# A change to a kernel

A Trainium2 kernel in Tile. Each change is traced through the code before it is run; then its result is given, and at the end why.

## The kernel

This version passes the check below. Parts that the changes do not touch are left out, as marked.

~~~python
from contextlib import ExitStack
import concourse.bass as bass
import concourse.tile as tile
from concourse import mybir
from concourse.bass import ds
from concourse.masks import make_identity
from concourse._compat import with_exitstack
F32 = mybir.dt.float32
F32R = mybir.dt.float32r
BF16 = mybir.dt.bfloat16
I32 = mybir.dt.int32
I16 = mybir.dt.int16
AF = mybir.ActivationFunctionType
OP = mybir.AluOpType
AX = mybir.AxisListType
PSUM = bass.MemoryType.PSUM
DRAM = bass.MemoryType.DRAM
# ... lines 18 to 22 left out
J = 18
S = J * 128
# ... lines 25 to 32 left out
):
    pool = ctx.enter_context(tc.tile_pool(name="flag", bufs=1))
    flag = pool.tile([1, 1], I32, name="flag")
# ... lines 36 to 49 left out
):
    nc = tc.nc
    N, D = x.shape
    E = src.shape[0]
    H, C1 = a_src1.shape
    HC = H * C1
    C2 = W2.shape[1]
    P = 125
    NB = N // P
    F = E // P
    NK1, NK2 = D // 128, HC // 128
    R1, R2 = HC + 2 * H, C2 + 2
    GB = 4
    NG = (NB + GB - 1) // GB
    assert NB * P == N and F * P == E and E >= S and NB <= 128
    const = ctx.enter_context(tc.tile_pool(name="const", bufs=1))
    dram = ctx.enter_context(tc.tile_pool(name="dram", bufs=1, space=DRAM))
    table1 = dram.tile([N, HC], F32, name="table1")
    table2 = dram.tile([N, C2], F32, name="table2")
# ... lines 69 to 75 stand in the diff
    make_identity(nc, ident)
    ident_b = const.tile([128, 128], BF16, name="ident_b")
    nc.vector.tensor_copy(ident_b, ident)
    ones_r = const.tile([1, P], F32R, name="ones_r")
    nc.vector.tensor_scalar(ones_r, ident[0:1, :P], 0.0, 1.0, op0=OP.mult, op1=OP.add)
    eps = const.tile([128, 1], F32, name="eps")
    nc.vector.memset(eps, EPS)
    iota_i = const.tile([128, 128], I32, name="iota_i")
    nc.gpsimd.iota(iota_i, pattern=[[1, 128]], base=0, channel_multiplier=0)
    iota_f = const.tile([128, 128], F32, name="iota_f")
    nc.vector.tensor_copy(iota_f, iota_i)
    node_i = const.tile([128, NB], I32, name="node_i")
    nc.gpsimd.iota(node_i, pattern=[[P, NB]], base=0, channel_multiplier=1)
    node_f = const.tile([128, NB], F32, name="node_f")
    nc.vector.tensor_copy(node_f, node_i)
    starts = const.tile([1, NB], I32, name="starts")
# ... lines 92 to 98 stand in the diff
    asad2 = const.tile([P, NB, 2], F32, name="asad2")
    def bcast(vec, n, parts=P):
        return bass.AP(tensor=vec.tensor, offset=vec.offset, ap=[[0, parts], [1, n]])
    def rows(t, b):
        return t[b * P:(b + 1) * P, :]
    def by_chunk(vec, pool, n, name):
        t = pool.tile([128, n], F32, name=name)
        nc.sync.dma_start(t, vec.rearrange("(k p) -> p k", p=128))
        return t
    def parts_of(vec, n, pool, name):
        v = pool.tile([1, n], F32, name=name + "_f")
        nc.sync.dma_start(v, vec[None, :])
        r = pool.tile([1, 2, n], F32R, name=name + "_r")
        nc.vector.tensor_copy(r[:, 0, :], v)
        nc.vector.tensor_sub(r[:, 1, :], v, r[:, 0, :].bitcast(F32))
# ... lines 114 to 133 stand in the diff
            d_i = ep.tile([P, F + 1], I32, name="d_i")
            nc.sync.dma_start(d_i[:, :F], dst.rearrange("(p f) -> p f", f=F))
            nc.sync.dma_start(d_i[:P - 1, F:], dst.rearrange("(p f) -> p f", f=F)[1:, 0:1])
            nc.sync.dma_start(d_i[P - 1:, F:], dst[E - 1:E][None, :])
            s_i = ep.tile([P, F], I32, name="s_i")
            nc.sync.dma_start(s_i, src.rearrange("(p f) -> p f", f=F))
            d_f = ep.tile([P, F + 1], F32, name="d_f")
            nc.vector.tensor_copy(d_f, d_i)
            d16 = ep.tile([P, F], I16, name="d16")
            nc.vector.tensor_copy(d16, d_f[:, :F])
            nc.sync.dma_start(dst16_d.rearrange("(p f) -> p f", f=F), d16)
            cnt = ep.tile([P, NB + 1], F32, name="cnt")
            less = ep.tile([P, NB, F], BF16, name="less")
            nc.vector.tensor_tensor(less, d_f[:, None, :F].to_broadcast([P, NB, F]),
                                    base_f[:P, :, None].to_broadcast([P, NB, F]), OP.is_lt)
            nc.vector.tensor_reduce(cnt[:, :NB], less, axis=AX.X, op=OP.add)
            down = ep.tile([P, F], F32, name="down")
            nc.vector.tensor_tensor(down, d_f[:, :F], d_f[:, 1:], OP.is_gt)
            nc.vector.tensor_reduce(cnt[:, NB:], down, axis=AX.X, op=OP.add)
# ... lines 153 to 159 left out
            nc.vector.tensor_scalar(st_f, tot[:, :NB], float(E - S), None, op0=OP.min)
# ... lines 161 to 163 left out
            nc.vector.tensor_scalar(bad[:, NB - 1:NB], tot[:, NB - 1:NB], float(E - S), None, op0=OP.is_lt)
            nc.vector.tensor_sub(bad[:, :NB - 1], tot[:, 1:NB], tot[:, :NB - 1])
            nc.vector.tensor_scalar(bad[:, :NB - 1], bad[:, :NB - 1], float(S), None, op0=OP.is_gt)
            flag_f = ep.tile([1, 1], F32, name="flag_f")
            nc.vector.tensor_reduce(flag_f, bad, axis=AX.X, op=OP.max)
            nc.vector.tensor_copy(flag, flag_f)
            s_f = ep.tile([P, F], F32, name="s_f")
            nc.vector.tensor_copy(s_f, s_i)
            _, lo = divided(ep, s_f, [P, F], "sl")
# ... lines 173 to 183 stand in the diff
                wd = ep.tile([128, 128], I32, name="wd", bufs=2)
                ws = ep.tile([128, 128], I32, name="ws", bufs=2)
                for k in range(n):
                    st = start_of(b0 + k)
                    nc.sync.dma_start(wd[k * J:(k + 1) * J, :],
                                      dst[ds(st, S)].rearrange("(j p) -> j p", p=128))
# ... lines 190 to 195 stand in the diff
                    pt = pe.tile([128, 512], F32, name="pe")
                    nc.tensor.transpose(pt[:, :n * J], tf[:n * J, :], ident[:n * J, :n * J])
                    nc.vector.tensor_copy(to[:, b0 * J:(b0 + n) * J], pt[:, :n * J])
            nc.vector.tensor_tensor(rel_s.rearrange("p (b j) -> p b j", j=J),
                                    dst_s.rearrange("p (b j) -> p b j", j=J),
                                    base_f[:, :, None].to_broadcast([128, NB, J]), OP.subtract)
            nc.vector.tensor_copy(idx_s, src_s)
            q, _ = divided(ep, src_s, [128, NB * J], "sh")
            nc.vector.tensor_copy(hi_s, q)
            nc.vector.memset(keep, 0.0)
            nc.vector.tensor_tensor(keep[:NB, 1:S], k16[:, 1:], k16[:, :S - 1], OP.is_equal)
# ... lines 207 to 217 stand in the diff
            nc.sync.dma_start(ab, bcast(a, heads * cols, 128))
            for k in range(nk):
                t = tmp.tile([128, heads, cols], F32, name="at" + tags, tag=tags + "t")
                nc.gpsimd.tensor_tensor(t.rearrange("p h c -> p (h c)"), w[:, k, :heads * cols], ab, OP.mult)
# ... lines 222 to 238 stand in the diff
            tc.tile_pool(name="pd1", bufs=1, space=PSUM) as pp:
        w1 = wp.tile([128, NK1, R1], F32, name="w1")
        for k in range(NK1):
            nc.scalar.dma_start(w1[:, k, :HC], W1[k * 128:(k + 1) * 128, :])
        fold(dp, "f1", w1, NK1, H, C1, a_src1, a_dst1)
        f = R1 // 3
        hT = None
# ... lines 246 to 252 stand in the diff
            nc.sync.dma_start(xt, rows(x, b))
            mu, rstd = norm_stats(dp, xt, D)
            nc.vector.tensor_scalar(xt, xt, mu, rstd, op0=OP.subtract, op1=OP.mult)
            o = (b % GB) * P
            for k0 in range(0, NK1, 3):
                pt = pp.tile([128, 4, 128], F32, name="pt", bufs=2)
                for k in range(3):
                    nc.tensor.transpose(pt[:, k, :P], xt[:, (k0 + k) * 128:(k0 + k + 1) * 128], ident[:P, :P])
                nc.scalar.activation(hT[:, k0:k0 + 3, o:o + P], pt[:, :3, :P], AF.Relu)
            row = dp.tile([P, HC], F32, name="row")
            for i in range(3):
                pm = pp.tile([P, 512], F32, name="pm", bufs=4)
                for k in range(NK1):
                    nc.tensor.matmul(pm[:, :f], hT[:, k, o:o + P], w1[:, k, i * f:(i + 1) * f],
                                     start=(k == 0), stop=(k == NK1 - 1))
                n = min(f, HC - i * f)
                nc.scalar.activation(row[:, i * f:i * f + n], pm[:, :n], AF.Copy)
                if n < f:
                    nc.vector.tensor_copy(asad1[:, b, :], pm[:, n:f])
# ... lines 272 to 278 stand in the diff
        with tc.tile_pool(name="so", bufs=1) as so:
            own = so.tile([128, J, V, NB], F32, name="own")
            with tc.tile_pool(name="sb", bufs=2) as sb:
                part = sb.tile([P, 3, NB * V], BF16, name="part", bufs=1)
                rest = sb.tile([P, NB * V], F32, name="rest", bufs=1)
                flat = asad.rearrange("p b v -> p (b v)")
                nc.vector.tensor_copy(part[:, 0, :], flat)
                nc.vector.tensor_sub(rest, flat, part[:, 0, :])
                nc.vector.tensor_copy(part[:, 1, :], rest)
                nc.vector.tensor_sub(part[:, 2, :], rest, part[:, 1, :])
                tabs = sb.tile([P, 3, heads, NB], BF16, name="tabs", bufs=1)
                tabd = sb.tile([P, NB, 3, V], BF16, name="tabd", bufs=1)
                for i in range(3):
                    v = part[:, i, :].rearrange("p (b v) -> p b v", v=V)
                    nc.vector.tensor_copy(tabs[:, i], v[:, :, :heads].rearrange("p b h -> p h b"))
                    nc.vector.tensor_copy(tabd[:, :, i, :], v)
                for b in range(NB):
                    st = start_of(b)
                    bd = sb.tile([128, S], I16, name="bd", bufs=1)
                    nc.sync.dma_start(bd, dst16_d[ds(st, S)][None, :].to_broadcast([128, S]))
                    bs = sb.tile([128, S], I16, name="bs", bufs=1)
                    nc.sync.dma_start(bs, slo16_d[ds(st, S)][None, :].to_broadcast([128, S]))
                    ohd = sb.tile([128, S], BF16, name="ohd")
                    nc.vector.tensor_scalar(ohd, bd, node_f[:, b:b + 1], None, op0=OP.is_equal)
                    ohs = sb.tile([128, S], BF16, name="ohs")
                    nc.vector.tensor_scalar(ohs, bs, node_f[:, 0:1], None, op0=OP.is_equal)
                    ohh = sb.tile([128, J, NB], F32, name="ohh")
                    nc.vector.tensor_tensor(
                        ohh, iota_f[:, None, :NB].to_broadcast([128, J, NB]),
                        hi_s[:, b * J:(b + 1) * J, None].to_broadcast([128, J, NB]), OP.is_equal)
                    pick = sb.tile([128, J, heads, NB], F32, name="pick")
                    for j0 in range(0, J, G):
                        n = min(G, J - j0)
                        pq = pp.tile([128, 512], F32, name="pq", bufs=5)
# ... lines 313 to 317 left out
                        nc.vector.tensor_tensor(
                            pick[:, j0:j0 + n], q,
                            ohh[:, j0:j0 + n, None, :].to_broadcast([128, n, heads, NB]), OP.mult)
                    nc.vector.tensor_reduce(al[:, :, :, b], pick, axis=AX.X, op=OP.add)
                    pd = pp.tile([128, J, 3, V], F32, name="pd", bufs=1)
# ... lines 323 to 325 left out
                    nc.vector.tensor_reduce(own[:, :, :, b], pd.rearrange("p j t v -> p j v t"),
                                            axis=AX.X, op=OP.add)
# ... lines 328 to 330 left out
            with tc.tile_pool(name="sr", bufs=1) as sr:
                xs = sr.tile([R, S], F32, name="xs")
                fw = sr.tile([R, S], F32, name="fw")
                bw = sr.tile([R, S], F32, name="bw")
                eo = sr.tile([128, J, heads, NB], F32, name="eo")
                m = sr.tile([128, J, heads, NB], F32, name="m")
                s = sr.tile([128, J, heads, NB], F32, name="s")
                a_s, a_d = own[:, :, :heads, :], own[:, :, heads:, :]
                def to_rows(t):
                    for j0 in range(0, J, 4):
                        n = min(4, J - j0)
                        pq = pp.tile([128, 512], F32, name="pq", bufs=5)
# ... lines 343 to 345 left out
                        nc.scalar.activation(xs[:, j0 * 128:(j0 + n) * 128], pq[:R, :n * 128], AF.Copy)
                def to_slots(t, then):
                    for j0 in range(0, J, G):
                        n = min(G, J - j0)
                        pq = pp.tile([128, 512], F32, name="pq", bufs=5)
# ... lines 351 to 354 left out
                to_rows(al)
                nc.vector.tensor_tensor_scan(fw, pen[:R, 0:S], xs, 0.0, op0=OP.add, op1=OP.max)
                nc.vector.tensor_tensor_scan(bw[:, ::-1], pen[:R, 1:S + 1][:, ::-1], xs[:, ::-1], 0.0,
# ... lines 358 to 362 left out
                nc.vector.tensor_add(al, al, a_d)
                nc.vector.scalar_tensor_tensor(fl(al), fl(al), SLOPE, fl(al), op0=OP.mult, op1=OP.max)
                nc.vector.tensor_sub(al, al, m)
                nc.scalar.activation(al, al, AF.Exp)
                nc.vector.tensor_add(eo, a_s, a_d)
                nc.vector.scalar_tensor_tensor(fl(eo), fl(eo), SLOPE, fl(eo), op0=OP.mult, op1=OP.max)
                nc.vector.tensor_sub(eo, eo, m)
                nc.scalar.activation(eo, eo, AF.Exp)
                to_rows(al)
                nc.vector.tensor_tensor_scan(fw, keep[:R, 0:S], xs, 0.0, op0=OP.mult, op1=OP.add)
                nc.vector.tensor_tensor_scan(bw[:, ::-1], keep[:R, 1:S + 1][:, ::-1], xs[:, ::-1], 0.0,
                                             op0=OP.mult, op1=OP.add)
                nc.vector.tensor_add(fw, fw, bw)
                nc.vector.tensor_sub(fw, fw, xs)
                to_slots(fw, lambda js, p: nc.vector.tensor_add(s[:, js], p, eo[:, js]))
# ... lines 378 to 392 stand in the diff
        todo = iter(())
        for b in range(NB):
# ... lines 395 to 401 stand in the diff
                                     start=(k == 0), stop=False)
            for j in range(J):
                c = b * J + j
                g = gp.tile([128, width], F32R, name="g", bufs=ahead)
                gf = g.bitcast(F32)
# ... lines 407 to 414 stand in the diff
                        cs = slice(h * cols, (h + 1) * cols)
                        a = al[:, j, h, b:b + 1]
                        nc.scalar.activation(hi[:, cs], gf[:, cs], AF.Copy, scale=a)
                        nc.vector.scalar_tensor_tensor(g[:, cs], gf[:, cs], a, hi[:, cs].bitcast(F32),
                                                       op0=OP.mult, op1=OP.subtract)
                    for t in (hi, g):
                        for i in range(2):
                            nc.tensor.matmul(pa[:, i, :f], oh[:, :P], t[:, i * f:(i + 1) * f],
                                             start=False, stop=(j == J - 1 and t is g))
                else:
                    w = gp.tile([128, heads, P], F32, name="w", bufs=4)
                    for h in range(heads):
                        a = al[:, j, h, b:b + 1]
                        if heads == 1:
                            nc.vector.tensor_scalar(w[:, h, :], iota_f[:, :P], rel_s[:, c:c + 1], a,
                                                    op0=OP.is_equal, op1=OP.mult)
                        else:
                            nc.scalar.activation(w[:, h, :], oh[:, :P].bitcast(F32), AF.Copy, scale=a)
# ... lines 433 to 464 stand in the diff
                nc.sync.dma_start(h0[:, :, :nb * P], h0T_d[gi][:, :, :nb * P])
                for half in range(2):
                    rt = wp.tile([128, GB, NK2 // 2, P], F32, name="rt", bufs=2)
                    for mi in range(NK2 // 2):
                        mm = half * (NK2 // 2) + mi
                        pm = pr.tile([128, 512], F32, name="pr", bufs=2)
                        for k in range(NK1):
                            nc.tensor.matmul(pm[:, :nb * P], wr1[:, k, mm * 128:(mm + 1) * 128],
                                             h0[:, k, :nb * P], start=(k == 0), stop=(k == NK1 - 1))
                        nc.scalar.activation(rt[:, :nb, mi, :], pm[:, :nb * P].rearrange("p (b n) -> p b n", n=P),
                                             AF.Identity, bias=br1_c[:, mm:mm + 1])
# ... lines 476 to 478 left out
        with tc.tile_pool(name="w2", bufs=1) as wp, tc.tile_pool(name="g1", bufs=1) as gp, \
                tc.tile_pool(name="e1", bufs=2) as ep, tc.tile_pool(name="pg1", bufs=1, space=PSUM) as pp:
            w2 = wp.tile([128, NK2, R2], F32, name="w2")
            for k in range(NK2):
                nc.scalar.dma_start(w2[:, k, :C2], W2[k * 128:(k + 1) * 128, :])
            b1_r = parts_of(b1, HC, wp, "b1")
            g1_c = by_chunk(g1, wp, NK2, "g1_c")
            be1_c = by_chunk(be1, wp, NK2, "be1_c")
            fold(wp, "f2", w2, NK2, 1, C2, a_src2, a_dst2)
# ... lines 488 to 501 stand in the diff
                        nc.scalar.activation(hT[:, k0 + k, :], pt[:, k, :P], AF.Relu,
                                             bias=be1_c[:, k0 + k:k0 + k + 1], scale=g1_c[:, k0 + k:k0 + k + 1])
                    nc.vector.tensor_add(hT[:, k0:k0 + 4, :], hT[:, k0:k0 + 4, :], rt[:, k0:k0 + 4, :])
                yield
                nc.sync.dma_start(h1T_d[b], hT)
                row = ep.tile([P, C2], F32, name="row2")
                halves = [(0, 384), (384, R2 - 384)]
                pms = [pp.tile([P, 512], F32, name=f"p2{i}", bufs=1) for i in range(2)]
                for k in range(NK2):
                    yield
                    for pm, (o, n) in zip(pms, halves):
                        nc.tensor.matmul(pm[:, :n], hT[:, k, :], w2[:, k, o:o + n],
                                         start=(k == 0), stop=(k == NK2 - 1))
                yield
                for pm, (o, n) in zip(pms, halves):
                    nc.scalar.activation(row[:, o:o + 384], pm[:, :384], AF.Copy)
# ... lines 518 to 527 stand in the diff
            for k in range(NK2):
                nc.scalar.dma_start(wr2[:, k, :], Wr2[k * 128:(k + 1) * 128, :])
            ball = wp.tile([P, C2], F32, name="ball")
            nc.sync.dma_start(ball, bcast(br2, C2))
# ... lines 532 to 567 stand in the diff
    tc: tile.TileContext,
    x, src, dst,
    W1, a_src1, a_dst1, b1, g1, be1, Wr1, br1,
    W2, a_src2, a_dst2, b2, g2, be2, Wr2, br2,
    out,
):
    nc = tc.nc
    N, D = x.shape
    E = src.shape[0]
    H, C1 = a_src1.shape
    HC = H * C1
    C2 = W2.shape[1]
    P = 125
    NB = N // P
    NT = E // P
    TB = 5
    KB = NT // TB
    CR = NT // TB
    assert NB * P == N and NT * P == E and KB * TB == NT and NB <= P and CR <= 128
    R1, R2 = HC + H, C2 + 4
    NK1, NK2 = D // 128, HC // 128
# ... lines 589 to 591 left out
    const = ctx.enter_context(tc.tile_pool(name="const", bufs=1))
    state = ctx.enter_context(tc.tile_pool(name="state", bufs=1))
    dram = ctx.enter_context(tc.tile_pool(name="dram", bufs=1, space=DRAM))
    table1 = dram.tile([N, R1], F32, name="table1")
    table2 = dram.tile([N, R2], F32, name="table2")
    res1_d = dram.tile([N, HC], F32, name="res1_d")
    res2_d = dram.tile([N, C2], F32, name="res2_d")
    items_d = dram.tile([2, NI], I16, name="items_d")
    ident = const.tile([128, 128], F32, name="ident")
    make_identity(nc, ident)
    eps = const.tile([128, 1], F32, name="eps")
    nc.vector.memset(eps, EPS)
    iota_i = const.tile([P, P], I32, name="iota_i")
    nc.gpsimd.iota(iota_i, pattern=[[1, P]], base=0, channel_multiplier=0)
    iota_f = const.tile([P, P], F32, name="iota_f")
    nc.vector.tensor_copy(iota_f, iota_i)
    base_f = const.tile([P, NB], F32, name="base_f")
    nc.vector.tensor_scalar(base_f, iota_f[:, :NB], float(P), None, op0=OP.mult)
    acc = state.tile([P, NB * R1], F32, name="acc")
    mx_all = state.tile([P, NB * H], F32, name="mx_all")
    s_all = state.tile([P, NB * H], F32, name="s_all")
    ad_all = state.tile([P, NB * H], F32, name="ad_all")
    dst_all = state.tile([P, NT + TB], F32, name="dst_all")
    src_all = state.tile([P, NT + TB], I32, name="src_all")
    items = state.tile([1, 2 * NI], I16, name="items")
    count = state.tile([1, 1], I32, name="count")
    def bcast(vec, n, parts=P):
        return bass.AP(tensor=vec.tensor, offset=vec.offset, ap=[[0, parts], [1, n]])
    def rows(t, b):
        return t[b * P:(b + 1) * P, :]
    def edges_prologue():
        with tc.tile_pool(name="ep", bufs=1) as ep, tc.tile_pool(name="epp", bufs=1, space=PSUM) as epp:
            mnmx = ep.tile([CR, 2, TB], F32, name="mnmx")
            for name, v, all_ in (("d", dst, dst_all), ("s", src, src_all)):
                vi = ep.tile([CR, TB, P], I32, name="vi")
# ... lines 627 to 629 left out
                pt = epp.tile([P, NT], F32, name="pt" + name)
                for c in range(TB):
                    nc.tensor.transpose(pt[:, c * CR:(c + 1) * CR], vf[:, c, :], ident[:CR, :CR])
                nc.vector.memset(all_[:, NT:], -1 if name == "d" else 0)
                nc.vector.tensor_copy(all_[:, :NT], pt)
                if name == "d":
                    nc.vector.tensor_reduce(mnmx[:, 0, :], vf, axis=AX.X, op=OP.min)
                    nc.vector.tensor_reduce(mnmx[:, 1, :], vf, axis=AX.X, op=OP.max)
            pr = epp.tile([NB, 2, 512], F32, name="pr")
            for m in range(2):
                for c in range(TB):
                    nc.tensor.transpose(pr[:, m, c * CR:(c + 1) * CR],
                                        mnmx[:, m, c:c + 1].to_broadcast([CR, NB]), ident[:CR, :CR])
            node_i = ep.tile([NB, 1], I32, name="node_i")
# ... lines 644 to 647 left out
            nc.vector.tensor_scalar(n1, n0, float(P - 1), None, op0=OP.add)
            ti = ep.tile([NB, NT], I32, name="ti")
# ... lines 650 to 653 left out
            nc.vector.tensor_scalar(rel, pr[:, 0, :NT], n1, None, op0=OP.is_le)
            nc.vector.scalar_tensor_tensor(rel, pr[:, 1, :NT], n0, rel, op0=OP.is_ge, op1=OP.mult)
# ... lines 656 to 658 left out
            nc.vector.tensor_scalar(t2, tf, -1.0, float(NT), op0=OP.mult, op1=OP.add)
            nc.vector.tensor_mul(cand[:, 1, :], t2, rel)
            ends = ep.tile([NB, 2], F32, name="ends")
            nc.vector.tensor_reduce(ends, cand, axis=AX.X, op=OP.max)
            lo = ep.tile([NB, 2], F32, name="lo")
            nc.vector.tensor_scalar(lo[:, 0:1], ends[:, 1:2], -1.0, float(NT), op0=OP.mult, op1=OP.add)
            nc.vector.tensor_sub(lo[:, 1:2], ends[:, 0:1], lo[:, 0:1])
            steps = ep.tile([NB, KB], F32, name="steps")
            nc.vector.tensor_scalar(steps, tf[:, :KB], float(TB), lo[:, 1:2], op0=OP.mult, op1=OP.is_lt)
            nblk = ep.tile([NB, 1], F32, name="nblk")
            nc.vector.tensor_reduce(nblk, steps, axis=AX.X, op=OP.add)
            bi = ep.tile([NB, NB], I32, name="bi")
            nc.gpsimd.iota(bi, pattern=[[1, NB]], base=0, channel_multiplier=-1)
            tri = ep.tile([NB, 2, NB], F32, name="tri")
            nc.vector.tensor_scalar(tri[:, 0, :], bi, 0.0, None, op0=OP.is_ge)
            nc.vector.tensor_scalar(tri[:, 1, :], bi, 0.0, None, op0=OP.is_gt)
            nblk_b = ep.tile([NB, P], F32, name="nblk_b")
            nc.vector.tensor_copy(nblk_b, nblk.to_broadcast([NB, P]))
            lo_b = ep.tile([NB, P], F32, name="lo_b")
            nc.vector.tensor_copy(lo_b, lo[:, 0:1].to_broadcast([NB, P]))
# ... lines 679 to 684 left out
            ii = ep.tile([P, NIK], I32, name="ii")
# ... lines 686 to 688 left out
            i_b = i_f[:, :, None].to_broadcast([P, NIK, NB])
            past = ep.tile([P, NIK, NB], F32, name="past")
            nc.vector.tensor_tensor(past, i_b, o[:, 0:1, :].to_broadcast([P, NIK, NB]), OP.is_ge)
            res = ep.tile([P, 2, NIK], F32, name="res")
            nc.vector.tensor_reduce(res[:, 0, :], past, axis=AX.X, op=OP.add)
            sel = ep.tile([P, NIK, NB], F32, name="sel")
            nc.vector.tensor_tensor(sel, i_b, o[:, 1:2, :].to_broadcast([P, NIK, NB]), OP.is_ge)
            nc.vector.tensor_sub(sel, sel, past)
            first = ep.tile([P, 1, NB], F32, name="first")
            nc.vector.scalar_tensor_tensor(first[:, 0, :], o[:, 1, :], -float(TB), o[:, 2, :],
                                           op0=OP.mult, op1=OP.add)
            nc.vector.tensor_mul(sel, sel, first.to_broadcast([P, NIK, NB]))
            nc.vector.tensor_reduce(res[:, 1, :], sel, axis=AX.X, op=OP.add)
            nc.vector.scalar_tensor_tensor(res[:, 1, :], i_f, float(TB), res[:, 1, :],
                                           op0=OP.mult, op1=OP.add)
            nc.vector.tensor_scalar(res[:, 0, :], res[:, 0, :], float(NB - 1), None, op0=OP.min)
            nc.vector.tensor_scalar(res[:, 1, :], res[:, 1, :], float(NT - 1), 0.0, op0=OP.min, op1=OP.max)
            resi = ep.tile([P, 2, NIK], I16, name="resi")
# ... lines 707 to 709 left out
    def fold(pool, tmp, tags, w, nk, heads, cols, a_s, a_d, name):
        wa = pool.tile([128, nk, 2 * heads], F32, name=name)
        for m, a in ((0, a_s), (1, a_d)):
            ab = tmp.tile([128, heads * cols], F32, name=name + "b", tag=tags[0])
            nc.sync.dma_start(ab, bcast(a, heads * cols, 128))
            for k in range(nk):
                t = tmp.tile([128, heads, cols], F32, name=name + "t", tag=tags[1])
                nc.gpsimd.tensor_tensor(t.rearrange("p h c -> p (h c)"), w[:, k, :], ab, OP.mult)
                nc.vector.tensor_reduce(wa[:, k, m * heads:(m + 1) * heads], t, axis=AX.X, op=OP.add)
        return wa
    def norm_stats(pool, z, n):
        f = n // 2
        st = pool.tile([P, 2, 6], F32, name="bn_st")
        for i in range(2):
            nc.vector.bn_stats(st[:, i, :], z[:, i * f:(i + 1) * f])
        mv = pool.tile([P, 2], F32, name="bn_mv")
        nc.vector.bn_aggr(mv, st)
        sd = pool.tile([P, 1], F32, name="bn_sd")
        nc.scalar.activation(sd, mv[:, 1:2], AF.Sqrt, bias=eps[:P])
        rstd = pool.tile([P, 1], F32, name="bn_rs")
        nc.vector.reciprocal(rstd, sd)
        return mv[:, 0:1], rstd
    def transposed(pool, psum, z, nk, func):
        zT = pool.tile([128, nk, P], F32, name="zT")
        for k0 in range(0, nk, 4):
            n = min(4, nk - k0)
            pt = psum.tile([128, 4, 128], F32, name="p_t", bufs=2)
            for k in range(n):
                nc.tensor.transpose(pt[:, k, :P], z[:, (k0 + k) * 128:(k0 + k + 1) * 128], ident[:P, :P])
            nc.scalar.activation(zT[:, k0:k0 + n, :], pt[:, :n, :P], func)
        return zT
    def dense(pool, psum, b, zT, nk, w, wa, wr, br_b, heads, cols, R, table, res_d):
        width = heads * cols
# ... lines 743 to 755 left out
        for i in range(2):
            pm = psum.tile([P, 512], F32, name="p_m", bufs=5)
            for k in range(nk):
                nc.tensor.matmul(pm[:, :f], zT[:, k, :], w[:, k, i * f:(i + 1) * f],
                                 start=(k == 0), stop=(k == nk - 1))
            nc.scalar.activation(row[:, i * f:(i + 1) * f], pm[:, :f], AF.Copy)
        nc.sync.dma_start(rows(table, b), row)
        for i in range(2):
            cs = slice(i * f, (i + 1) * f)
            rt = pool.tile([P, f], F32, name="rt")
            pm = psum.tile([P, 512], F32, name="p_m", bufs=5)
            for k in range(nk):
                nc.tensor.matmul(pm[:, :f], zT[:, k, :], wr[:, k, cs],
                                 start=(k == 0), stop=(k == nk - 1))
            nc.vector.tensor_add(rt, pm[:, :f], br_b[:, cs])
            nc.sync.dma_start(rows(res_d, b)[:, cs], rt)
    def attend(heads, cols, R, table):
        width = heads * cols
        f = width // 2
        n_items = nc.values_load(count[0:1, 0:1], min_val=0, max_val=NI)
        def item(iv, m):
            at = ds(iv, 1) if m == 0 else ds(iv + NI, 1)
            return nc.values_load(items[0:1, at], engines=[DVE], min_val=0,
                                  max_val=(NB if m == 0 else NT) - 1)
        with tc.tile_pool(name="gp", bufs=1) as gp, tc.tile_pool(name="lw", bufs=2) as lw, \
                tc.tile_pool(name="lp", bufs=1, space=PSUM) as lp:
            gs = [gp.tile([P, TB, R], F32, name=f"g{i}") for i in range(2)]
            def load(pipe, iv):
                b, t0 = item(iv, 0), item(iv, 1)
                rel = pipe.intermediate_tile([P, TB], F32, name="rel")
                nc.vector.tensor_tensor(rel, dst_all[:, ds(t0, TB)],
                                        base_f[:, ds(b, 1)].to_broadcast([P, TB]), OP.subtract)
                idx = pipe.intermediate_tile([P, TB], I32, name="idx")
                nc.vector.tensor_copy(idx, src_all[:, ds(t0, TB)])
                g = gs[pipe.idx_to_use]
                for j in range(TB):
                    nc.gpsimd.indirect_dma_start(
                        out=g[:, j, :], out_offset=None, in_=table[:, :],
                        in_offset=bass.IndirectOffsetOnAxis(ap=idx[:, j:j + 1], axis=0))
                return rel, idx
            def weigh(pipe, iv, loaded):
                rel, _ = loaded
                g = gs[pipe.idx_to_use]
                b = item(iv, 0)
                hs = ds(b * heads, heads)
                oh = pipe.intermediate_tile([P, TB, P], F32, name="oh")
                nc.vector.tensor_tensor(oh, iota_f[:, None, :].to_broadcast([P, TB, P]),
                                        rel[:, :, None].to_broadcast([P, TB, P]), OP.is_equal)
                pen = lw.tile([P, TB, P], F32, name="pen")
                nc.vector.tensor_scalar(pen, oh, -1.0, BIG, op0=OP.add, op1=OP.mult)
                po = lp.tile([P, 8, 128], F32, name="po")
                for j in range(TB):
                    nc.tensor.transpose(po[:, j, :P], oh[:, j, :], ident[:P, :P])
                ohT = lw.tile([P, TB, P], F32, name="ohT")
                nc.scalar.activation(ohT, po[:, :TB, :P], AF.Copy)
# ... lines 811 to 851 left out
            def add(pipe, iv, weighed):
                oh, r, ex = weighed
                g = gs[pipe.idx_to_use]
                b = item(iv, 0)
                ps = lp.tile([P, heads], F32, name="ps")
# ... lines 857 to 874 left out
    with tc.tile_pool(name="w1", bufs=1) as wp, tc.tile_pool(name="d1", bufs=2) as dp:
# ... lines 876 to 880 left out
        with tc.tile_pool(name="wr1", bufs=1) as wrp, tc.tile_pool(name="pd1", bufs=1, space=PSUM) as pp:
# ... lines 882 to 887 left out
            for b in range(NB):
                xt = dp.tile([P, D], F32, name="xt", bufs=3)
                nc.sync.dma_start(xt, rows(x, b))
                mu, rstd = norm_stats(dp, xt, D)
# ... lines 892 to 899 left out
    with tc.tile_pool(name="wr2", bufs=1) as wp, tc.tile_pool(name="d2", bufs=2) as dp, \
            tc.tile_pool(name="pd2", bufs=1, space=PSUM) as pp:
# ... lines 902 to 913 left out
        for b in range(NB):
# ... lines 915 to 922 left out
            mu, rstd = norm_stats(dp, z, HC)
# ... lines 924 to 930 left out
    with tc.tile_pool(name="v3", bufs=1) as wp, tc.tile_pool(name="d3", bufs=3) as dp:
# ... lines 932 to 937 left out
        for b in range(NB):
            rt = dp.tile([P, C2], F32, name="r2t")
            nc.sync.dma_start(rt, rows(res2_d, b))
            xt = dp.tile([P, C2], F32, name="x2t")
# ... lines 942 to 945 left out
            mu, rstd = norm_stats(dp, z, C2)
# ... lines 947 to 968 left out
    for i, (shape, dtype) in enumerate(_OUTS):
# ... lines 970 to 976 left out
~~~

## The check

Each version is built for the chip and then run in the instruction-level simulator with its race detector on. The run must end, and the outputs must be finite and agree with the reference within bounds. A version can fail by a data race, a semaphore race, a deadlock, NaN or inf, wrong values, a read of memory that it has not written, or a refusal by the build. The simulator fills memory that was never written with NaN and refuses most reads of bytes that still belong to an earlier tile. Tile gives a tile its slot at its first write; tiles of one tag take their slots in the order in which the code first writes them, while other ready work may be reordered; a deadlock over slots is found when the kernel is built. The race detector takes semaphore waits and drains, with what follows from them, as order. Queue order serves between TensorE's matmuls and transposes, except in the row-tile case below; on another engine it does not order a compute instruction's write after an earlier compute instruction's read, whatever the distance. It also counts as data races, when nothing orders them, two engines on one PSUM bank and 32-partition quadrant, reads included; two matmuls from different row tiles of one tiling mode into one bank and quadrant; and two Pool instructions in which different Q7 cores both read or both write the same 16 partitions, the cores being counted from each operand's start partition. A wait on an engine's compute instruction covers its earlier compute instructions. Most reads of SBUF or PSUM bytes last written under another tensor's name are refused, padding included.

## Change 1, to the kernel above

~~~diff
--- before.py
+++ after.py
@@ -69,7 +69,8 @@
     h0T_d = dram.tile([NG, 128, NK1, GB * P], F32, name="h0T_d")
     r1T_d = dram.tile([NB, 128, NK2, P], F32, name="r1T_d")
     h1T_d = dram.tile([NB, 128, NK2, P], F32, name="h1T_d")
-    xr_d = dram.tile([N, C2], F32, name="xr_d")
+    alo1_d = dram.tile([128 * NB * J, H + 1], F32, name="alo1_d")
+    alo2_d = dram.tile([128 * NB * J, 2], F32, name="alo2_d")
     dst16_d = dram.tile([E], I16, name="dst16_d")
     slo16_d = dram.tile([E], I16, name="slo16_d")
     ident = const.tile([128, 128], F32, name="ident")
@@ -92,7 +93,8 @@
     rel_s = const.tile([128, NB * J], F32, name="rel_s")
     idx_s = const.tile([128, NB * J], I32, name="idx_s")
     hi_s = const.tile([128, NB * J], F32, name="hi_s")
-    last_s = const.tile([128, J, NB], F32, name="last_s")
+    dst_s = const.tile([128, NB * J], F32, name="dst_s")
+    at_last = const.tile([128, NB], I32, name="at_last")
     keep = const.tile([H * NB, S + 2], BF16, name="keep")
     pen = const.tile([H * NB, S + 2], BF16, name="pen")
     asad1 = const.tile([P, NB, 2 * H], F32, name="asad1")
@@ -114,20 +116,20 @@
         return r
     def start_of(b):
         return nc.values_load(starts[0:1, b:b + 1], engines=[SP], min_val=0, max_val=E - S)
-    def divided(pool, v, shape, name):
+    def divided(pool, v, shape, name, by=P):
         t = pool.tile(shape, F32, name=name + "t")
-        nc.vector.tensor_scalar(t, v, 1.0 / P, -0.5 + 0.5 / P, op0=OP.mult, op1=OP.add)
+        nc.vector.tensor_scalar(t, v, 1.0 / by, -0.5 + 0.5 / by, op0=OP.mult, op1=OP.add)
         ti = pool.tile(shape, I32, name=name + "i")
         nc.vector.tensor_copy(ti, t)
         q = pool.tile(shape, F32, name=name + "q")
         nc.vector.tensor_copy(q, ti)
-        nc.vector.scalar_tensor_tensor(t, q, -float(P), v, op0=OP.mult, op1=OP.add)
+        nc.vector.scalar_tensor_tensor(t, q, -float(by), v, op0=OP.mult, op1=OP.add)
         up = pool.tile(shape, F32, name=name + "u")
-        nc.vector.tensor_scalar(up, t, float(P), None, op0=OP.is_ge)
+        nc.vector.tensor_scalar(up, t, float(by), None, op0=OP.is_ge)
         nc.vector.tensor_add(q, q, up)
         nc.vector.tensor_scalar(up, t, 0.0, None, op0=OP.is_lt)
         nc.vector.tensor_sub(q, q, up)
-        nc.vector.scalar_tensor_tensor(t, q, -float(P), v, op0=OP.mult, op1=OP.add)
+        nc.vector.scalar_tensor_tensor(t, q, -float(by), v, op0=OP.mult, op1=OP.add)
         return q, t
     def edge_list(pe):
         with tc.tile_pool(name="el", bufs=1) as ep:
@@ -173,11 +175,11 @@
             l16 = ep.tile([P, F], I16, name="l16")
             nc.vector.tensor_copy(l16, lo)
             nc.sync.dma_start(slo16_d.rearrange("(p f) -> p f", f=F), l16)
-    def windows(pe, pk):
+    def windows(pe):
         per = 126 // J
         with tc.tile_pool(name="wn", bufs=1) as ep:
             k16 = ep.tile([NB, S], I16, name="k16")
-            dst_s = ep.tile([128, NB * J], F32, name="dst_s")
+            upto = ep.tile([128, NB], F32, name="upto")
             src_s = ep.tile([128, NB * J], F32, name="src_s")
             for b0 in range(0, NB, per):
                 n = min(per, NB - b0)
@@ -190,6 +192,11 @@
                     nc.sync.dma_start(ws[k * J:(k + 1) * J, :],
                                       src[ds(st, S)].rearrange("(j p) -> j p", p=128))
                     nc.sync.dma_start(k16[b0 + k:b0 + k + 1, :], dst16_d[ds(st, S)][None, :])
+                    bd = ep.tile([128, S], I16, name="bdw")
+                    nc.sync.dma_start(bd, dst16_d[ds(st, S)][None, :].to_broadcast([128, S]))
+                    le = ep.tile([128, S], BF16, name="le", bufs=2)
+                    nc.vector.tensor_scalar(le, bd, node_f[:, b0 + k:b0 + k + 1], None, op0=OP.is_le)
+                    nc.scalar.activation(le, le, AF.Copy, accum_out=upto[:, b0 + k:b0 + k + 1])
                 for t, to in ((wd, dst_s), (ws, src_s)):
                     tf = ep.tile([128, 128], F32, name="tf", bufs=2)
                     nc.vector.tensor_copy(tf[:n * J, :], t[:n * J, :])
@@ -207,11 +214,12 @@
             for h in range(1, H):
                 nc.sync.dma_start(keep[h * NB:(h + 1) * NB, :], keep[:NB, :])
             nc.vector.tensor_scalar(pen, keep, -1.0, BIG, op0=OP.add, op1=OP.mult)
-            pl = pk.tile([128, J, 32], BF16, name="pk")
-            for j in range(J):
-                nc.tensor.transpose(pl[:, j, :NB], keep[:NB, 1 + j * 128:1 + (j + 1) * 128],
-                                    ident_b[:NB, :NB])
-            nc.vector.tensor_scalar(last_s, pl[:, :, :NB], -1.0, 1.0, op0=OP.mult, op1=OP.add)
+            nc.vector.tensor_scalar(upto, upto, -1.0, 0.0, op0=OP.add, op1=OP.max)
+            jj, pp_ = divided(ep, upto, [128, NB], "ul", 128)
+            nc.vector.tensor_scalar(pp_, pp_, float(NB * J), None, op0=OP.mult)
+            nc.vector.tensor_add(pp_, pp_, jj)
+            nc.vector.scalar_tensor_tensor(pp_, iota_f[:, :NB], float(J), pp_, op0=OP.mult, op1=OP.add)
+            nc.vector.tensor_copy(at_last, pp_)
     def fold(tmp, tags, w, nk, heads, cols, a_s, a_d):
         for m, a in ((0, a_s), (1, a_d)):
             ab = tmp.tile([128, heads * cols], F32, name="ab" + tags, tag=tags + "a")
@@ -222,17 +230,23 @@
                 o = heads * cols + m * heads
                 nc.vector.tensor_reduce(w[:, k, o:o + heads], t, axis=AX.X, op=OP.add)
     def norm_stats(pool, z, n):
+        for _ in norm_steps(pool, z, n):
+            pass
+        return norm_steps.found
+    def norm_steps(pool, z, n):
         f = n // 2
         st = pool.tile([P, 2, 6], F32, name="bn_st")
         for i in range(2):
             nc.vector.bn_stats(st[:, i, :], z[:, i * f:(i + 1) * f])
         mv = pool.tile([P, 2], F32, name="bn_mv")
         nc.vector.bn_aggr(mv, st)
+        yield
         sd = pool.tile([P, 1], F32, name="bn_sd")
         nc.scalar.activation(sd, mv[:, 1:2], AF.Sqrt, bias=eps[:P])
+        yield
         rstd = pool.tile([P, 1], F32, name="bn_rs")
         nc.vector.reciprocal(rstd, sd)
-        return mv[:, 0:1], rstd
+        norm_steps.found = mv[:, 0:1], rstd
     base_f = const.tile([128, NB], F32, name="base_f")
     nc.vector.tensor_scalar(base_f, iota_f[:, :NB], float(P), None, op0=OP.mult)
     with tc.tile_pool(name="w1", bufs=1) as wp, tc.tile_pool(name="d1", bufs=2) as dp, \
@@ -246,7 +260,7 @@
         for b in range(NB):
             if b == 4:
                 edge_list(pp)
-                windows(pp, pp)
+                windows(pp)
             if b % GB == 0:
                 hT = dp.tile([128, NK1, GB * P], F32, name="hT")
             xt = dp.tile([P, D], F32, name="xt", bufs=3)
@@ -272,7 +286,7 @@
             nc.sync.dma_start(rows(table1, b), row)
             if b % GB == GB - 1 or b == NB - 1:
                 nc.sync.dma_start(h0T_d[b // GB][:, :, :o + P], hT[:, :, :o + P])
-    def softmax(heads, asad, al, alo, pp):
+    def softmax(heads, asad, al, alo_d, pp):
         V = 2 * heads
         G = 512 // (heads * NB)
         G = min(G, 6 if J % 6 == 0 and heads == 1 else G)
@@ -378,15 +392,12 @@
                 nc.vector.tensor_scalar(s, s, 1e-16, None, op0=OP.add)
                 nc.vector.reciprocal(s, s)
                 nc.vector.tensor_mul(al, al, s)
-                nc.vector.tensor_mul(eo, eo, s)
-                nc.vector.tensor_tensor(eo, eo, last_s[:, :, None, :].to_broadcast([128, J, heads, NB]), OP.mult)
-                to = alo.rearrange("p b j c -> p j c b")
-                nc.scalar.activation(to[:, :, :heads, :], eo, AF.Copy)
-                nc.vector.tensor_tensor(to[:, :, heads:V, :], eo, to[:, :, :heads, :].bitcast(F32), OP.subtract)
-                nc.scalar.activation(to[:, :, V, :], last_s, AF.Copy)
-                nc.scalar.activation(to[:, :, V + 1, :], last_s, AF.Copy)
-    def sums(heads, cols, table, al, alo, bias, split, ahead, gp, pp, end):
-        V = 2 * heads
+                alo = sr.tile([128, NB, J, heads + 1], F32, name="alo")
+                nc.vector.tensor_tensor(alo.rearrange("p b j c -> p j c b")[:, :, :heads, :], eo, s, OP.mult)
+                nc.scalar.activation(alo[:, :, :, heads], dst_s.rearrange("p (b j) -> p b j", j=J), AF.Copy)
+                nc.sync.dma_start(alo_d.rearrange("(p r) c -> p r c", p=128),
+                                  alo.rearrange("p b j c -> p (b j) c"))
+    def sums(heads, cols, table, al, alo_d, bias, split, ahead, gp, pp, end):
         width = heads * cols
         f = width // 2
         n = min(cols, f)
@@ -395,7 +406,7 @@
             own = gp.tile([P, width], F32, name="own", bufs=2)
             nc.sync.dma_start(own, rows(table, b))
             pa = pp.tile([P, 2, 512], F32, name="pa", bufs=2)
-            ps = pp.tile([P, V + 2], F32, name="ps", bufs=1)
+            ao = gp.tile([128, heads + 1], F32, name="ao", bufs=2)
             for i in range(2):
                 for k in range(2):
                     nc.tensor.matmul(pa[:, i, :f], ones_r, bias[:, k, i * f:(i + 1) * f],
@@ -407,8 +418,13 @@
                 nc.gpsimd.indirect_dma_start(
                     out=gf, out_offset=None, in_=table[:, :],
                     in_offset=bass.IndirectOffsetOnAxis(ap=idx_s[:, c:c + 1], axis=0))
-                oh = gp.tile([128, 128], F32R, name="oh", bufs=8)
-                nc.vector.tensor_scalar(oh, iota_f, rel_s[:, c:c + 1], None, op0=OP.is_equal)
+                if j == 2:
+                    nc.gpsimd.indirect_dma_start(
+                        out=ao, out_offset=None, in_=alo_d[:, :],
+                        in_offset=bass.IndirectOffsetOnAxis(ap=at_last[:, b:b + 1], axis=0))
+                if split(j) or heads > 1:
+                    oh = gp.tile([128, 128], F32R, name="oh", bufs=8)
+                    nc.vector.tensor_scalar(oh, iota_f, rel_s[:, c:c + 1], None, op0=OP.is_equal)
                 if split(j):
                     hi = gp.tile([128, width], F32R, name="hi", bufs=4)
                     for h in range(heads):
@@ -433,32 +449,30 @@
                     for o in range(0, width, n):
                         nc.tensor.matmul(pa[:, o // f, o % f:o % f + n], w[:, o // cols, :], gf[:, o:o + n],
                                          start=False, stop=(j == J - 1 and (o + n) % f == 0))
-                nc.tensor.matmul(ps, oh[:, :P], alo[:, b, j, :], start=(j == 0), stop=(j == J - 1))
                 next(todo, None)
-            pc = gp.tile([P, V + 2], F32, name="pc", bufs=2)
-            nc.vector.tensor_copy(pc, ps)
-            ao = gp.tile([P, heads], F32, name="ao", bufs=2)
-            nc.vector.tensor_add(ao, pc[:, :heads], pc[:, heads:V])
-            nc.vector.tensor_scalar(pc[:, V:V + 1], pc[:, V:V + 1], -1.0, 1.0, op0=OP.mult, op1=OP.add)
-            nc.vector.tensor_scalar(ao, ao, pc[:, V:V + 1], None, op0=OP.add)
+            iso = gp.tile([P, 1], F32, name="iso", bufs=2)
+            nc.vector.tensor_tensor(iso, ao[:P, heads:], node_f[:P, b:b + 1], OP.not_equal)
+            aw = gp.tile([P, heads], F32, name="aw", bufs=2)
+            nc.vector.tensor_scalar(aw, ao[:P, :heads], iso, None, op0=OP.max)
             z = gp.tile([P, width], F32, name="z", bufs=2)
             for o in range(0, width, n):
-                nc.vector.scalar_tensor_tensor(z[:, o:o + n], own[:, o:o + n], ao[:, o // cols:o // cols + 1],
+                nc.vector.scalar_tensor_tensor(z[:, o:o + n], own[:, o:o + n], aw[:, o // cols:o // cols + 1],
                                                pa[:, o // f, o % f:o % f + n], op0=OP.mult, op1=OP.add)
+            for _ in todo:
+                pass
             todo = end(b, z)
             next(todo)
         for _ in todo:
             pass
     with tc.tile_pool(name="m1", bufs=1) as mp:
         al1 = mp.tile([128, J, H, NB], F32, name="al1")
-        alo1 = mp.tile([128, NB, J, 2 * H + 2], F32R, name="alo1")
         with tc.tile_pool(name="wr1", bufs=1) as wp, tc.tile_pool(name="pr1", bufs=1, space=PSUM) as pr, \
                 tc.tile_pool(name="ps1", bufs=1, space=PSUM) as pp:
             wr1 = wp.tile([128, NK1, HC], F32, name="wr1")
             for k in range(NK1):
                 nc.scalar.dma_start(wr1[:, k, :], Wr1[k * 128:(k + 1) * 128, :])
             br1_c = by_chunk(br1, wp, NK2, "br1_c")
-            softmax(H, asad1, al1, alo1, pp)
+            softmax(H, asad1, al1, alo1_d, pp)
             for gi in range(NG):
                 nb = min(GB, NB - gi * GB)
                 h0 = wp.tile([128, NK1, GB * P], F32, name="h0", bufs=2)
@@ -488,14 +502,16 @@
             def end1(b, z):
                 rt = ep.tile([128, NK2, P], F32, name="r1t")
                 nc.sync.dma_start(rt, r1T_d[b])
-                mu, rstd = norm_stats(ep, z, HC)
+                yield from norm_steps(ep, z, HC)
+                mu, rstd = norm_steps.found
                 nc.vector.tensor_scalar(z, z, mu, rstd, op0=OP.subtract, op1=OP.mult)
                 yield
                 yield
                 hT = ep.tile([128, NK2, P], F32, name="h1T")
                 for k0 in range(0, NK2, 4):
                     yield
-                    pt = pp.tile([128, 4, 128], F32, name="pt", bufs=1)
+                    yield
+                    pt = pp.tile([128, 4, 128], F32, name="pt", bufs=2)
                     for k in range(4):
                         nc.tensor.transpose(pt[:, k, :P], z[:, (k0 + k) * 128:(k0 + k + 1) * 128], ident[:P, :P])
                     for k in range(4):
@@ -518,10 +534,10 @@
                     if n > 384:
                         nc.vector.tensor_copy(asad2[:, b, :], pm[:, 384:n])
                 nc.sync.dma_start(rows(table2, b), row)
-            sums(H, C1, table1, al1, alo1, b1_r, lambda j: j % 3 != 1, 9, gp, pp, end1)
+            sums(H, C1, table1, al1, alo1_d, b1_r, lambda j: j % 9 not in (2, 7), 12, gp, pp, end1)
     with tc.tile_pool(name="m2", bufs=1) as mp:
         al2 = mp.tile([128, J, 1, NB], F32, name="al2")
-        alo2 = mp.tile([128, NB, J, 4], F32R, name="alo2")
+        xrs = mp.tile([P, NB, C2], F32, name="xrs")
         with tc.tile_pool(name="wr2", bufs=1) as wp, tc.tile_pool(name="pr2", bufs=1, space=PSUM) as pr, \
                 tc.tile_pool(name="ps2", bufs=1, space=PSUM) as pp:
             wr2 = wp.tile([128, NK2, C2], F32, name="wr2")
@@ -532,36 +548,33 @@
             be2_b = wp.tile([P, C2], F32, name="be2_b")
             nc.sync.dma_start(be2_b, bcast(be2, C2))
             nc.vector.tensor_add(ball, ball, be2_b)
-            softmax(1, asad2, al2, alo2, pp)
+            softmax(1, asad2, al2, alo2_d, pp)
             for b in range(NB):
                 h1 = wp.tile([128, NK2, P], F32, name="h1", bufs=3)
                 nc.sync.dma_start(h1, h1T_d[b])
                 xt = wp.tile([P, D], F32, name="x2t", bufs=3)
                 nc.sync.dma_start(xt, rows(x, b))
                 nc.gpsimd.tensor_tensor(xt, xt, ball, OP.add)
-                xr = wp.tile([P, C2], F32, name="xr", bufs=3)
                 for i in range(2):
                     pm = pr.tile([P, 512], F32, name="pr", bufs=2)
                     for k in range(NK2):
                         nc.tensor.matmul(pm[:, :384], h1[:, k, :], wr2[:, k, i * 384:(i + 1) * 384],
                                          start=(k == 0), stop=(k == NK2 - 1))
-                    nc.vector.tensor_add(xr[:, i * 384:(i + 1) * 384], pm[:, :384], xt[:, i * 384:(i + 1) * 384])
-                nc.sync.dma_start(rows(xr_d, b), xr)
+                    nc.vector.tensor_add(xrs[:, b, i * 384:(i + 1) * 384], pm[:, :384], xt[:, i * 384:(i + 1) * 384])
         with tc.tile_pool(name="w3", bufs=1) as wp, tc.tile_pool(name="g2", bufs=1) as gp, \
                 tc.tile_pool(name="e2", bufs=2) as ep, tc.tile_pool(name="pg2", bufs=1, space=PSUM) as pp:
             b2_r = parts_of(b2, C2, wp, "b2")
             g2_b = wp.tile([P, C2], F32, name="g2_b")
             nc.sync.dma_start(g2_b, bcast(g2, C2))
             def end2(b, z):
-                xr = ep.tile([P, C2], F32, name="xr2")
-                nc.sync.dma_start(xr, rows(xr_d, b))
-                mu, rstd = norm_stats(ep, z, C2)
+                yield from norm_steps(ep, z, C2)
+                mu, rstd = norm_steps.found
                 nc.vector.tensor_scalar(z, z, mu, rstd, op0=OP.subtract, op1=OP.mult)
                 nc.vector.tensor_mul(z, z, g2_b)
-                nc.vector.tensor_add(z, z, xr)
+                nc.vector.tensor_add(z, z, xrs[:, b, :])
                 nc.scalar.dma_start(rows(out, b), z)
                 yield
-            sums(1, C2, table2, al2, alo2, b2_r, lambda j: j % 3 == 1, 16, gp, pp, end2)
+            sums(1, C2, table2, al2, alo2_d, b2_r, lambda j: j % 3 == 1, 16, gp, pp, end2)
 @with_exitstack
 def any_order(
     ctx: ExitStack,
~~~

### Trace

1. Hunks in order.
- `xr_d` goes; DRAM tiles `alo1_d`, `alo2_d` come, 128·NB·J rows each.
- `last_s` goes; `dst_s` moves into `const`; `at_last` [128, NB] I32 is added.
- `divided` gains `by=P`.
- `windows` loses its `pk` PSUM tile and gains `bdw`, `le`, `upto` and index arithmetic.
- `norm_stats` is split over the generator `norm_steps`.
- `softmax` stores an SBUF `alo` to `alo_d`.
- `sums` drops `ps` and its matmuls, gathers `ao` at j == 2, builds `oh` conditionally, and adds `iso`, `aw` and a drain of `todo`.
- `end1` has more yields and `pt` bufs 2. `split` and `ahead` change (9 to 12).
- `xrs` [P, NB, C2] replaces the trip through DRAM.

2. Sizes. N is not printed. `pd` [128, J, 3, V] with J = 18 in one bank suggests V = 8, H = 4; `halves` and `384` suggest C2 = 768. `keep` has H·NB rows, so NB ≤ 32, and 16 is taken for the hand runs. HC = 1024 fits `f = R1 // 3` = 344 and NK2 = 8.

3. Does the slot index point to the right row? Slot t of a window lies in row k·J + t // 128 of `wd`, and the transpose puts it at partition t % 128, column b·J + t // 128 of `dst_s`. `upto[p, b]` counts window entries with dst ≤ 125b + p. For a sorted list the last slot of that node is `upto` − 1; the max with 0 covers an empty prefix. The code forms pp·(NB·J) + jj + b·J. `alo_d.rearrange("(p r) c -> p r c", p=128)` has row p·NB·J + r, and `alo` flattened over (b j) gives r = b·J + j. These agree. The largest row is 127·288 + 15·18 + 17 = 36863, the last of 36864. Partitions 125 to 127 count next-block nodes, still at most S, hence in bounds.

4. Does `divided` with 128 give the quotient? For v = 127: 127/128 − 0.5 + 1/256 = 0.496, rounds to 0. For v = 128: 0.504, rounds to 1. For v = 2303: 17.496, gives 17. The up/down corrections use `by` too. Tiles "ult", "uli", "ulq", "ulu" are distinct from "sl" and "sh". `pp_` is "ult" and `jj` is "ulq", so changing one leaves the other.

5. Is `upto` written before its read, and exactly? `nc.scalar.activation(le, le, AF.Copy, accum_out=upto[:, ...])` fills one fp32 column per block, b = 0 to NB − 1, over batches of 7. The Trainium skill says ScalarE's accumulator output adds fp32 results along the free dimension; a sum of at most 2304 ones is exact. The output column is fp32, so the bf16 elements do not lower the sum. That a new instruction starts from zero is not stated by the skill in so many words; this is the residue. The in-place `le` covers the same elements on both sides. The int16 input with an fp32 column scalar mirrors `ohd`; a stream is converted to fp32 on read, and node numbers are far below 2^24.

6. Are the bytes of `bdw` there? `dst16_d` is written in `edge_list`, which runs before `windows(pp)` at b == 4, and Tile tracks the DRAM tile. `st` comes from `start_of` on SP and the DMA issues on `nc.sync`.

7. Does any reader of `last_s`, `pk` or `xr_d` remain? In printed lines, none; the left-out ranges cannot be checked. `V` leaves `sums`; its printed uses there were `ps`, `pc` and `ao`, all replaced. `ident_b` merely loses a reader.

8. `softmax` tail. The product writes `alo` as [128, J, heads, NB] from `eo` and the reciprocal `s`; column `heads` takes `dst_s` viewed as [128, NB, J]. Both cover all of `alo`, so the store reads no NaN. `dst_s` was filled through `to[:, b0 * J:(b0 + n) * J]` in `const`, so it survives the `wn` pool. The store reads `alo` before `sr` is reused; Tile orders the release.

9. Does dropping the mask change values? Formerly one last slot per node contributed through the one-hot. Now that slot is gathered directly. For a node with no edge, the slot at `upto` − 1 belongs to another node, so `not_equal` gives 1 and max(weight, 1) is 1, provided the weight is not above 1. It is eo / (sum including eo + 1e-16), so at most 1 up to rounding. With an edge, `iso` = 0 and the nonnegative weight stays. That matches the former `1 − count` term.

10. `ao` ordering. It is first written at j == 2 by the Pool gather and read after the loop by VectorE. With bufs 2, block 2's gather waits for `aw` of block 0. VectorE's `aw` of block 0 needs only block 0's gather and earlier VectorE work, whose `g` tiles stand earlier on Pool. No cycle forms. The gather of `alo_d` waits for the store's completion through the DRAM tile.

11. Conditional `oh`. Split branches read `oh`; the other branch reads it only when heads > 1. In layer 2, j = 0 is not split and heads = 1, so `w` comes from `iota_f` and `rel_s`. Every use has a definition in the same trip.

12. Accumulation flags. Layer 1, j = 17: 17 % 9 = 8, split, so `t is g` closes both banks. Layer 2: 17 % 3 = 2, unsplit, o = 0 and 384 both give (o + n) % 384 = 0. The bias matmul still starts each bank, and each `i` owns one 2 KiB bank.

13. Generators. `end1` yields 2 + 2 + 4 + 1 + 8 + 1 = 18 times; one `next` at creation and 18 in the next block make 19, which finishes it. The drain comes before `end(b, z)` anyway. `found` is set when `norm_steps` ends and read at once, so no other block overwrites it between. In `end2`, `z` with bufs 2 is finished before two further `z` writes.

14. PSUM: `pg1` has pa 2·2, pt 2, p20 and p21 1 each, total 8 banks: full, not over, since `ps` freed one. `pd1` loses `pk`.

15. SBUF. Layer 1: three more `g` buffers cost 12288 bytes, `dst_s` and `at_last` replace `last_s`, and `alo1` frees 11520. Layer 2: `xrs` takes 49152 at NB = 16. With g 49152, hi 12288, oh 4096, own and z 12288, w 2000, `w3` about 12288 and constants near 20 KiB, about 160 KiB results, below the roughly 208 KiB the Trainium skill gives as usable. A larger NB would tighten this; NB is unprinted.

16. `xrs[:, b, ...]` is written for both halves of every b in `m2`, which spans `end2`'s read. One input is PSUM and one SBUF, legal on VectorE.

17. Weighing. No printed line yields a fault. The riskiest new access is the `ao` gather; its index is closed by `"(p r) c -> p r c"` matching the arithmetic ending in `at_last`. Remaining risks are the accumulator's start and the space for `xrs`. The forecast is a pass.

Verdict before the run: it passes the check (chance of passing: 80 in 100).

### Result

The version passed the check. It also gave the right result on a Trainium2 chip.

## Why change 1 passed

A near version read memory that it had not written, or went out of bounds:

~~~text
RuntimeError: Attempt to read data for sbuf tensor asad2_101 (id: 24) accessed memory that's partially uninitialized
~~~

From that version to this one:

~~~diff
--- before.py
+++ after.py
@@ -459,4 +459,6 @@
                 nc.vector.scalar_tensor_tensor(z[:, o:o + n], own[:, o:o + n], aw[:, o // cols:o // cols + 1],
                                                pa[:, o // f, o % f:o % f + n], op0=OP.mult, op1=OP.add)
+            for _ in todo:
+                pass
             todo = end(b, z)
             next(todo)
@@ -504,6 +506,6 @@
                 mu, rstd = norm_steps.found
                 nc.vector.tensor_scalar(z, z, mu, rstd, op0=OP.subtract, op1=OP.mult)
-                for _ in range(3):
-                    yield
+                yield
+                yield
                 hT = ep.tile([128, NK2, P], F32, name="h1T")
                 for k0 in range(0, NK2, 4):
~~~

The riskiest place is the generator `end1`, whose tail is issued only if enough `next(todo)` calls reach it. Its last lines write `asad2[:, b, :]` and store `row` to `table2`. Each block gets one `next(todo)` at creation and J = 18 more from the next block's slot loop, 19 in all; the 19th finishes a generator of at most 18 yields.

With NK2 = 8 (not printed, but it fits the run) the passing version yields 2 in `norm_steps`, 2 after it, 4 in the `k0` loop, 1, then 8, then 1: 18. The near version had `for _ in range(3): yield`, so 19. Its 19th call stopped at the last yield, and `todo = end(b, z)` dropped the generator before its tail. Only the last block was finished, by the loop after the block loop. Hence `asad2` is "partially uninitialized"; the reader is likely the copy from `flat` in `softmax(1, asad2, ...)`.

Two edits cure it. Two yields instead of three make the count fit, and `for _ in todo: pass` before the replacement finishes any remainder whatever the count. Either alone would suffice by this count; not run apart. The kernel before the change had 14 yields, which protected it without a drain. The rule is Python's, read from the code; the message confirms it.

The trace in hindsight. The forecast was right. Step 13 decided it: it counted 18 yields against 19 calls and named the drain before `end(b, z)`, which is the mechanism the near version lacked. It did not say what an unfinished generator would leave unwritten. Step 2 guessed NB, H and HC, and steps 3, 13 and 15 rest on those sizes; step 7 rested partly on left-out lines. The result settles two doubts of this version: the start of the `accum_out` sum in step 5, both in the simulator and on the chip, and the room for `xrs` in step 15, since the version was built.

To carry over. When yields are added to a generator that a fixed loop advances, count its yields against the `next` calls it receives before it is replaced, and check that a drain issues whatever remains.
